# A change to a kernel

A Trainium2 kernel in Tile for eight cores. Each change is traced through the code before it is run; then its result is given, and at the end why.

## The inputs

From the reference program:

~~~python
kernel_name = 'mk_adaln_d1_jaxref_r4_969ac7'
_drawn_inputs = setup_float32
def setup_float32(seed: int=0):
    np.random.seed(seed)
    _w = jnp.asarray
    def _L0_attn_setup():
        import jax, jax.numpy as jnp
        import numpy as np
        HIDDEN = 512
        NUM_HEADS = 16
        HEAD_DIM = HIDDEN // NUM_HEADS
        RANK = 64
        BATCH = 1
        SEQ = 512
        key = jax.random.key(0)
        k1, k2, k3, k4, k5 = jax.random.split(key, 5)
        s_in = 0.02
        return {'hidden_states': jax.random.normal(k1, (BATCH, SEQ, HIDDEN), jnp.float32), 'Wq': jax.random.normal(k2, (RANK, HIDDEN), jnp.float32) * s_in, 'Wk': jax.random.normal(k3, (RANK, HIDDEN), jnp.float32) * s_in, 'Wv': jax.random.normal(k4, (HIDDEN, HIDDEN), jnp.float32) * s_in, 'Wo': jax.random.normal(k5, (HIDDEN, HIDDEN), jnp.float32) * s_in}
    _L0_attn_in = _L0_attn_setup()
    def _L0_ffn_setup():
        import math
        import jax, jax.numpy as jnp
        import numpy as np
        DIM = 512
        RANK = 8
        B, T = (4, 1024)
        def _orthogonal(key, n):
            a = jax.random.normal(key, (n, n), dtype=jnp.float32)
            q, r = jnp.linalg.qr(a)
            q = q * jnp.sign(jnp.diagonal(r))[None, :]
            return q
        key = jax.random.key(0)
        kx, kf = jax.random.split(key)
        x = jax.random.normal(kx, (B, T, DIM), dtype=jnp.float32)
        fkeys = jax.random.split(kf, RANK)
        factors = jnp.stack([_orthogonal(fkeys[r], DIM) * (r + 1) ** (-0.5) for r in range(RANK)])
        bias = jnp.zeros((DIM,), dtype=jnp.float32)
        return {'x': x, 'factors': factors, 'bias': bias}
    _L0_ffn_in = _L0_ffn_setup()
    _L0_c = _w((lambda *s: np.random.randn(*s).astype(np.float32) * 0.05)(4, 512))
    _L0_wmod = _w((lambda *s: np.random.randn(*s).astype(np.float32) * 0.05)(512, 6 * 512) * 512 ** (-0.5))
    _d = {'L0_attn_hidden_states': _L0_attn_in['hidden_states'], 'L0_attn_Wq': _L0_attn_in['Wq'], 'L0_attn_Wk': _L0_attn_in['Wk'], 'L0_attn_Wv': _L0_attn_in['Wv'], 'L0_attn_Wo': _L0_attn_in['Wo'], 'L0_ffn_factors': _L0_ffn_in['factors'], 'L0_ffn_bias': _L0_ffn_in['bias'], 'L0_c': _L0_c, 'L0_wmod': _L0_wmod}
    _x0 = _d['L0_attn_hidden_states']
    _d['L0_attn_hidden_states'] = jax.random.normal(jax.random.fold_in(jax.random.key(0), 1), (4, 1024, 512), dtype=_x0.dtype)
    del _x0
    return _d
def setup_float32(seed=0):
    import zlib
    import numpy as np
    out = dict(_drawn_inputs(seed))
    spreads = {'L0_ffn_bias': (0.0, 0.877)}
    factors = {'L0_attn_Wq': 7.96, 'L0_attn_Wk': 7.449, 'L0_attn_Wv': 7.243, 'L0_attn_Wo': 7.234}
    for name, (base, spread) in spreads.items():
        noise = np.random.default_rng([zlib.crc32(name.encode()), seed]).standard_normal(out[name].shape)
        drawn = base * np.exp(spread * noise) if base else spread * noise
        out[name] = jnp.asarray(drawn.astype(out[name].dtype))
    for name, factor in factors.items():
        out[name] = (out[name] * factor).astype(out[name].dtype)
    return out
def setup_inputs():
    return {k: jnp.asarray(v).astype(jnp.bfloat16) for k, v in setup_float32(0).items()}
~~~

## The kernel

This version passes the check below. Lines that stand in the diff are not repeated here, as marked.

~~~python
from concourse import bass, mybir
from concourse.libnrt import (
    PhysicalAddress,
    get_dma_mask_from_physical,
    logical_to_physical_core_id,
)
from concourse.kernels.custom_comms.operand import DstId, remote_transfer
from concourse.masks import make_identity
F32 = mybir.dt.float32
BF16 = mybir.dt.bfloat16
F16 = mybir.dt.float16
ALU = mybir.AluOpType
ACTF = mybir.ActivationFunctionType
ET = mybir.EngineType
AX = mybir.AxisListType
P = 128
D = 512
EPS = 1e-5
MAX_SCALE = 64.0
def input_shard_spec():
# ... lines 21 to 28 stand in the diff
    def __init__(self, arm):
        self.arm = arm
        self.rank = arm.logical % 8
        self.first = arm.logical - self.rank
    def phys(self, rank):
        return logical_to_physical_core_id(self.first + rank, self.arm.node_id_4)
    def mask(self, rank):
        return get_dma_mask_from_physical(self.arm.pa.phys, self.phys(rank))
    def mask_between(self, src, dst):
        return get_dma_mask_from_physical(self.phys(src), self.phys(dst))
# ... lines 39 to 51 stand in the diff
def arms(tc, engines):
    for arm in tc.SwitchCoreId(engines, n=256):
# ... lines 54 to 418 stand in the diff
~~~

## The check

Each version is built for the chip and then run in the instruction-level simulator with its race detector on. The run must end, and the outputs must be finite and agree with the reference within bounds. A version can fail by a data race, a semaphore race, a deadlock, NaN or inf, wrong values, a read of memory that it has not written, or a refusal by the build. The simulator fills memory that was never written with NaN and refuses most reads of bytes that still belong to an earlier tile. Tile gives a tile its slot at its first write; tiles of one tag take their slots in the order in which the code first writes them, while other ready work may be reordered; a deadlock over slots is found when the kernel is built.

## Change 1, to the kernel above

~~~diff
--- before.py
+++ after.py
@@ -21,8 +21,8 @@
     cores = ("core_a", "core_b", "hbm")
     return {
         "L0_attn_hidden_states": (("core_a", "core_b"), "hbm", None),
-        "L0_attn_Wv": (None, cores),
-        "L0_ffn_factors": (None, cores, None),
+        "L0_attn_Wo": (("core_b", "hbm"), None),
+        "L0_ffn_factors": (None, ("core_b", "hbm"), None),
         "L0_wmod": (None, cores),
     }
 class Route:
@@ -39,13 +39,15 @@
     def dst(self, rank):
         pa = PhysicalAddress.from_phys(self.phys(rank))
         return DstId(rid=pa.rid, pnc=pa.pnc)
-    def all_masks(self):
+    def die_masks(self):
+        first = self.rank - self.rank % 4
         taken, res = 0, {}
-        order = sorted(range(8), key=lambda k: (bin(self.mask(k)).count("1"), k))
-        for k in order:
+        for k in sorted(
+            range(first, first + 4), key=lambda k: (bin(self.mask(k)).count("1"), k)
+        ):
             free = self.mask(k) & ~taken
-            mine = [e for e in range(16) if free >> e & 1][:2]
-            assert len(mine) == 2
+            mine = [e for e in range(16) if free >> e & 1][:4]
+            assert len(mine) == 4
             res[k] = sum(1 << e for e in mine)
             taken |= res[k]
         return res
@@ -54,365 +56,452 @@
         yield Route(arm)
 def kernel(tc, ins, outs):
     nc = tc.nc
-    x_in = ins["L0_attn_hidden_states"]
-    out = outs[0]
     with (
         tc.sbuf_pool(name="const", bufs=1) as cp,
         tc.sbuf_pool(name="work", bufs=2) as wp,
-        tc.psum_pool(name="ps_s", bufs=1) as ps_s,
-        tc.psum_pool(name="ps_t", bufs=1) as ps_t,
-        tc.psum_pool(name="ps_m", bufs=4) as ps_m,
+        tc.psum_pool(name="ps", bufs=1) as pp,
+        tc.manual_schedule(
+            engines={ET.PE, ET.Activation, ET.DVE, ET.Pool, ET.SP}
+        ),
     ):
-        def misc(shape, dt, name):
-            return ps_m.tile(shape, dt, name=name, tag="misc")
-        x_sb = cp.tile([P, 4, D], BF16, name="x_sb")
-        c_sb = cp.tile([4, D], BF16, name="c_sb")
-        wm_sb = cp.tile([P, 4, 384], BF16, name="wm_sb")
-        wqk_sb = cp.tile([P, D], BF16, name="wqk_sb")
-        wo_sb = cp.tile([P, 4, D], BF16, name="wo_sb")
-        wv_sb = cp.tile([P, 4, 64], BF16, name="wv_sb")
-        f_sb = cp.tile([P, 4, D], BF16, name="f_sb")
-        bias_sb = cp.tile([1, D], BF16, name="bias_sb")
-        nc.scalar.dma_start(out=c_sb[:], in_=ins["L0_c"][:, :])
-        nc.scalar.dma_start(
-            out=wm_sb[:], in_=ins["L0_wmod"][:, :].rearrange("(t p) c -> p t c", p=P)
-        )
-        for t in range(4):
-            nc.sync.dma_start(out=x_sb[:, t, :], in_=x_in[0, t * P : (t + 1) * P, :])
-        nc.sync.dma_start(
-            out=wo_sb[:], in_=ins["L0_attn_Wo"][:, :].rearrange("(t p) f -> p t f", p=P)
-        )
-        nc.sync.dma_start(
-            out=wv_sb[:], in_=ins["L0_attn_Wv"][:, :].rearrange("(t p) d -> p t d", p=P)
-        )
-        nc.sync.dma_start(out=wqk_sb[0:64, :], in_=ins["L0_attn_Wq"][:, :])
-        nc.sync.dma_start(out=wqk_sb[64:128, :], in_=ins["L0_attn_Wk"][:, :])
-        fr = ins["L0_ffn_factors"][:, :, :].rearrange("(g h) d e -> h d g e", h=2)
+        build(tc, nc, ins, outs[0], cp, wp, pp)
+def build(tc, nc, ins, out, cp, wp, pp):
+    def ps(tag, shape, dt, name):
+        return pp.tile(shape, dt, name=name, tag=tag)
+    def sb(shape, dt, name):
+        return cp.tile(shape, dt, name=name)
+    c_sb = sb([4, D], BF16, "c_sb")
+    x_sb = sb([P, 4, D], BF16, "x_sb")
+    wm_sb = sb([P, 4, 384], BF16, "wm_sb")
+    wqk_sb = sb([P, D], BF16, "wqk_sb")
+    wo_sb = sb([P, D], BF16, "wo_sb")
+    wv_sb = sb([P, 4, D], BF16, "wv_sb")
+    f_sb = sb([P, 8, D], BF16, "f_sb")
+    bias_sb = sb([1, D], BF16, "bias_sb")
+    x_in = ins["L0_attn_hidden_states"]
+    nc.scalar.dma_start(out=c_sb[:], in_=ins["L0_c"][:, :])
+    nc.sync.dma_start(out=x_sb[:, 0, :], in_=x_in[0, 0:P, :])
+    nc.sync.dma_start(
+        out=wm_sb[:], in_=ins["L0_wmod"][:, :].rearrange("(t p) c -> p t c", p=P)
+    )
+    for t in range(1, 4):
+        nc.sync.dma_start(out=x_sb[:, t, :], in_=x_in[0, t * P : (t + 1) * P, :])
+    nc.sync.dma_start(out=wqk_sb[0:64, :], in_=ins["L0_attn_Wq"][:, :])
+    nc.sync.dma_start(out=wqk_sb[64:128, :], in_=ins["L0_attn_Wk"][:, :])
+    nc.sync.dma_start(out=wo_sb[:], in_=ins["L0_attn_Wo"][:, :])
+    nc.sync.dma_start(
+        out=wv_sb[:], in_=ins["L0_attn_Wv"][:, :].rearrange("(t p) d -> p t d", p=P)
+    )
+    nc.sync.dma_start(
+        out=f_sb[:], in_=ins["L0_ffn_factors"][:, :, :].rearrange("r d e -> d r e")
+    )
+    nc.sync.dma_start(out=bias_sb[:], in_=ins["L0_ffn_bias"][:].unsqueeze(0))
+    id_b = sb([P, P], BF16, "id_b")
+    id_h = sb([P, P], F16, "id_h")
+    ones_row = sb([1, P], F16, "ones_row")
+    ones_col = sb([P, 1], BF16, "ones_col")
+    wake = sb([1, 1], F32, "wake")
+    make_identity(nc, id_b[:])
+    nc.vector.memset(wake[:], 0.0)
+    nc.vector.memset(ones_row[:], 1.0)
+    nc.vector.memset(ones_col[:], 1.0)
+    nc.scalar.activation(wake[:], wake[:], ACTF.Exp)
+    nc.vector.tensor_copy(id_h[:], id_b[:])
+    mrow = sb([1, 3072], F16, "mrow")
+    grow = sb([1, 3072], F16, "grow")
+    wvo = sb([P, 4, 4, P], BF16, "wvo")
+    fsum = sb([P, 4, D], BF16, "fsum")
+    ka = [sb([65, D], F16, f"ka{h}") for h in range(2)]
+    vp = [sb([P, 4, D], BF16, f"vp{h}") for h in range(2)]
+    recv = sb([P, 8, 4, D], BF16, "recv")
+    qa = sb([65, D], F16, "qa")
+    shared = [mrow, grow, wvo, fsum, ka[1], vp[1], recv]
+    with tc.collective(
+        replica_groups=[list(range(8))], shared_outs=[s[:] for s in shared], sems=13
+    ) as cc:
+        s_mod, s_g, s_wvo, s_f, s_k = cc.sems[0:5]
+        s_v = cc.sems[5:9]
+        s_o = cc.sems[9:13]
+        ct_ps = ps("r", [P, 4, 4], BF16, "ct_ps")
+        for t in range(4):
+            nc.tensor.transpose(
+                ct_ps[:, t, :], c_sb[:, t * P : (t + 1) * P], id_b[0:4, 0:4]
+            )
+        ce = sb([P, 4, 4], F32, "ce")
+        sct = sb([P, 4, 4, 2], BF16, "sct")
+        nc.scalar.activation(ce[:], ct_ps[:], ACTF.Exp, scale=-1.0)
+        st = sb([P, 4, 6], F32, "st")
+        ag = sb([P, 4, 2], F32, "ag")
+        rstd = sb([P, 4], F32, "rstd")
+        xn = sb([P, 4, D], F16, "xn")
+        xt = sb([P, 4, D], F16, "xt")
+        def stats(t):
+            nc.vector.bn_stats(st[:, t, :], x_sb[:, t, :])
+            nc.vector.bn_aggr(ag[:, t, :], st[:, t, :])
+        def rsq(sl):
+            nc.gpsimd.tensor_scalar(
+                out=rstd[:, sl], in0=ag[:, sl, 1], scalar1=EPS, scalar2=-0.5,
+                op0=ALU.add, op1=ALU.pow,
+            )
+        def norm(t):
+            nc.vector.tensor_scalar(
+                out=xn[:, t, :], in0=x_sb[:, t, :], scalar1=ag[:, t, 0:1],
+                scalar2=rstd[:, t : t + 1], op0=ALU.subtract, op1=ALU.mult,
+            )
+        def xpose(t, tag):
+            tp = ps(tag, [P, 4, P], F16, f"tp{t}")
+            for dt in range(4):
+                nc.tensor.transpose(tp[:, dt, :], xn[:, t, dt * P : (dt + 1) * P], id_h[:])
+            o = xt[:, :, t * P : (t + 1) * P]
+            if t % 2:
+                nc.vector.tensor_copy(o, tp[:])
+            else:
+                nc.scalar.copy(o, tp[:])
+        stats(0)
+        nc.vector.tensor_scalar_add(ce[:], ce[:], 1.0)
+        nc.vector.reciprocal(ce[:], ce[:])
+        for k in range(2):
+            nc.vector.tensor_tensor(out=sct[:, :, :, k], in0=ct_ps[:], in1=ce[:], op=ALU.mult)
+        m_ps = ps("y", [8, 384], F32, "m_ps")
+        for t in range(4):
+            nc.tensor.matmul(
+                m_ps[:], lhsT=sct[:, t, :, :].rearrange("p b k -> p (b k)"),
+                rhs=wm_sb[:, t, :], start=t == 0, stop=t == 3,
+            )
+        stats(1)
+        rsq(slice(0, 2))
+        stats(2)
+        mv = sb([8, 384], F16, "mv")
+        nc.scalar.copy(mv[:], m_ps[:])
+        inc = cc.remote_dma_broadcast_einops(
+            mrow[:], mv[:], remote_sem=s_mod, rearrange="R S c -> S () (R c)"
+        )
+        cc.wait_inc(s_mod, inc, acquire=[mrow[:]])
+        norm(0)
+        norm(1)
+        stats(3)
+        rsq(slice(2, 4))
+        ma = sb([8, 384], F32, "ma")
+        ms = sb([8, 384], F32, "ms")
+        mg = sb([8, 384], F16, "mg")
+        nc.scalar.activation(ma[:], m_ps[:], ACTF.Abs, scale=2.0)
+        xpose(0, "s")
+        xpose(1, "t")
+        wqkt = sb([P, 4, P], BF16, "wqkt")
+        wq_ps = ps("r", [P, 4, P], BF16, "wq_ps")
+        for t in range(4):
+            nc.tensor.transpose(wq_ps[:, t, :], wqk_sb[:, t * P : (t + 1) * P], id_b[:])
+        nc.scalar.copy(wqkt[:], wq_ps[:])
+        norm(2)
+        norm(3)
+        xpose(2, "o")
+        xpose(3, "x")
+        nc.vector.tensor_scalar(
+            out=ms[:], in0=m_ps[:], scalar1=0.0, scalar2=-0.5, op0=ALU.is_ge, op1=ALU.add
+        )
+        nc.vector.scalar_tensor_tensor(
+            out=mg[:], in0=ma[:], scalar=0.5, in1=ms[:], op0=ALU.max, op1=ALU.mult
+        )
+        inc = cc.remote_dma_broadcast_einops(
+            grow[:], mg[:], remote_sem=s_g, rearrange="R S c -> S () (R c)"
+        )
+        cc.wait_inc(s_g, inc, acquire=[grow[:]])
+        wot = sb([P, 4, P], BF16, "wot")
+        wot_ps = ps("r", [P, 4, P], BF16, "wot_ps")
+        for ft in range(4):
+            nc.tensor.transpose(wot_ps[:, ft, :], wo_sb[:, ft * P : (ft + 1) * P], id_b[:])
+        nc.scalar.copy(wot[:], wot_ps[:])
+        wvo_ps = ps("y", [P, 4, P], F32, "wvo_ps")
+        for dt in range(4):
+            for ft in range(4):
+                nc.tensor.matmul(
+                    wvo_ps[:, dt, :], lhsT=wv_sb[:, ft, dt * P : (dt + 1) * P],
+                    rhs=wot[:, ft, :], start=ft == 0, stop=ft == 3,
+                )
+        wvo_my = sb([P, 4, P], BF16, "wvo_my")
+        nc.scalar.copy(wvo_my[:], wvo_ps[:])
+        for rt in arms(tc, [ET.Pool]):
+            masks = rt.die_masks()
+            cc.remote_dma_fused(
+                [
+                    remote_transfer(
+                        dst_ids=[rt.dst(k)], dma_engine_mask=masks[k], remote_sem=s_wvo.sem,
+                        src=wvo_my[:], dst=wvo[:, rt.rank % 4, :, :],
+                    )
+                    for k in masks
+                ]
+            )
+        cc.wait_inc(s_wvo, 16, acquire=[wvo[:]])
+        one = ones_row[0:1, 0:1]
+        mc_ps = ps("r", [P, 4, 4], F32, "mc_ps")
+        for k, ch in enumerate((1, 4, 0, 3)):
+            for t in range(4):
+                o = ch * D + t * P
+                nc.tensor.matmul(
+                    mc_ps[:, k, t : t + 1], lhsT=mrow[0:1, o : o + P], rhs=one,
+                    start=True, stop=True,
+                )
+        mcol = sb([P, 4, 4], F32, "mcol")
+        msh = sb([P, 2, 4], F16, "msh")
+        nc.vector.tensor_scalar_add(mcol[:, 0:2, :], mc_ps[:, 0:2, :], 1.0)
+        nc.vector.tensor_copy(msh[:], mc_ps[:, 2:4, :])
+        nc.vector.tensor_copy(mcol[:, 2:4, :], mc_ps[:, 2:4, :])
+        wqm = sb([P, 4, P], F16, "wqm")
+        nc.vector.tensor_tensor(
+            out=wqm[:], in0=wqkt[:], in1=mcol[:, 0, :].unsqueeze(2).to_broadcast([P, 4, P]),
+            op=ALU.mult,
+        )
+        qb_ps = ps("r", [P, 1], F32, "qb_ps")
+        for t in range(4):
+            nc.tensor.matmul(
+                qb_ps[:], lhsT=wqkt[:, t, :], rhs=msh[:, 0, t : t + 1], start=t == 0, stop=t == 3
+            )
+        qb = sb([P, 1], F32, "qb")
+        nc.vector.tensor_copy(qb[:], qb_ps[:])
+        qk_ps = ps("y", [P, D], F32, "qk_ps")
+        for dt in range(4):
+            nc.tensor.matmul(
+                qk_ps[:], lhsT=wqm[:, dt, :], rhs=xt[:, dt, :], start=dt == 0, stop=dt == 3
+            )
+        ht = sb([P, 4, D], F16, "ht")
+        def mod(dt):
+            nc.vector.tensor_scalar(
+                out=ht[:, dt, :], in0=xt[:, dt, :], scalar1=mcol[:, 0, dt : dt + 1],
+                scalar2=mcol[:, 2, dt : dt + 1], op0=ALU.mult, op1=ALU.add,
+            )
+        mod(0)
+        mod(1)
+        nc.scalar.activation(
+            ka[0][0:64, :], qk_ps[64:128, :], ACTF.Identity, bias=qb[64:128, :]
+        )
+        nc.vector.tensor_scalar(
+            out=qa[0:64, :], in0=qk_ps[0:64, :], scalar1=qb[0:64, :], scalar2=None, op0=ALU.add
+        )
+        for rt in arms(tc, [ET.Pool]):
+            peer = rt.rank ^ 1
+            cc.remote_dma_fused(
+                [
+                    remote_transfer(
+                        dst_ids=[rt.dst(peer)], dma_engine_mask=rt.mask(peer),
+                        remote_sem=s_k.sem, src=ka[0][0:64, :], dst=ka[1][0:64, :],
+                    )
+                ]
+            )
+        cc.wait_inc(s_k, 16, acquire=[ka[1][0:64, :]])
+        mod(2)
+        mod(3)
+        g_bc = []
+        for k, ch in ((0, 2), (1, 5)):
+            g_ps = ps("r" if k else "x", [P, D], F32, f"g_ps{k}")
+            nc.tensor.matmul(
+                g_ps[:], lhsT=ones_row[:], rhs=grow[0:1, ch * D : (ch + 1) * D],
+                start=True, stop=True,
+            )
+            g = sb([P, D], BF16, f"g_bc{k}")
+            nc.scalar.copy(g[:], g_ps[:])
+            g_bc.append(g)
         for h in range(2):
-            nc.sync.dma_start(out=f_sb[h * 64 : (h + 1) * 64, :, :], in_=fr[h])
-        nc.sync.dma_start(out=bias_sb[:], in_=ins["L0_ffn_bias"][:].unsqueeze(0))
-        id_b = cp.tile([P, P], BF16, name="id_b")
-        id_h = cp.tile([P, P], F16, name="id_h")
-        id2 = cp.tile([P, 64], BF16, name="id2")
-        make_identity(nc, id_b[:])
-        nc.vector.tensor_copy(id_h[:], id_b[:])
-        nc.vector.tensor_copy(id2[0:64, :], id_b[0:64, 0:64])
-        nc.vector.tensor_copy(id2[64:128, :], id_b[64:128, 64:128])
-        ones_row = cp.tile([1, P], F16, name="ones_row")
-        nc.vector.memset(ones_row[:], 1.0)
-        ones_col = cp.tile([P, 1], BF16, name="ones_col")
-        nc.vector.memset(ones_col[:], 1.0)
-        mhalf = cp.tile([P, 4], F32, name="mhalf")
-        nc.vector.memset(mhalf[:], -0.5)
-        mrow = cp.tile([1, 3, 3072], F16, name="mrow")
-        wvo = cp.tile([P, 4, D], BF16, name="wvo")
-        fsum = cp.tile([P, 4, D], BF16, name="fsum")
-        ka = [cp.tile([66, D], F16, name=f"ka{h}") for h in range(2)]
-        vp = [cp.tile([P, 4, D], BF16, name=f"vp{h}") for h in range(2)]
-        recv = cp.tile([P, 8, 4, D], BF16, name="recv")
-        qa = cp.tile([66, D], F16, name="qa")
-        for h in range(2):
-            nc.vector.memset(ka[h][64:66, :], MAX_SCALE)
-        shared = [mrow, wvo, fsum, ka[1], vp[1], recv]
-        with tc.collective(
-            replica_groups=[list(range(8))], shared_outs=[s[:] for s in shared], sems=12
-        ) as cc:
-            s_mod, s_wvo, s_f, s_k = cc.sems[0:4]
-            s_v = cc.sems[4:8]
-            s_o = cc.sems[8:12]
-            ct_ps = misc([P, 4, 4], BF16, "ct_ps")
-            for t in range(4):
-                nc.tensor.transpose(
-                    ct_ps[:, t, :], c_sb[:, t * P : (t + 1) * P], id_b[0:4, 0:4]
-                )
-            ce = cp.tile([P, 4, 4], F32, name="ce")
-            nc.scalar.activation(ce[:], ct_ps[:], ACTF.Exp, scale=-1.0)
-            nc.vector.tensor_scalar_add(ce[:], ce[:], 1.0)
-            nc.vector.reciprocal(ce[:], ce[:])
-            sct = cp.tile([P, 4, 4, 2], BF16, name="sct")
-            for k in range(2):
-                nc.vector.tensor_tensor(
-                    out=sct[:, :, :, k], in0=ct_ps[:], in1=ce[:], op=ALU.mult
-                )
-            m_ps = misc([8, 384], F32, "m_ps")
-            for t in range(4):
-                nc.tensor.matmul(
-                    m_ps[:],
-                    lhsT=sct[:, t, :, :].rearrange("p b k -> p (b k)"),
-                    rhs=wm_sb[:, t, :],
-                    start=t == 0,
-                    stop=t == 3,
-                )
-            mv = cp.tile([8, 3, 384], F16, name="mv")
-            ma = cp.tile([8, 384], F32, name="ma")
-            ms = cp.tile([8, 384], F32, name="ms")
-            nc.scalar.copy(mv[:, 0, :], m_ps[:])
-            nc.vector.tensor_scalar_add(mv[:, 1, :], m_ps[:], 1.0)
-            nc.scalar.activation(ma[:], m_ps[:], ACTF.Abs, scale=2.0)
-            nc.vector.tensor_scalar(
-                out=ms[:], in0=m_ps[:], scalar1=0.0, scalar2=-0.5, op0=ALU.is_ge, op1=ALU.add
-            )
+            nc.scalar.activation(
+                ka[h][64:65, :], g_bc[0][64:65, :], ACTF.Copy, bias=MAX_SCALE, scale=0.0
+            )
+        s_t, pts, x2s, x2bs, rinvs, rs2s, h2s = {}, {}, {}, {}, {}, {}, {}
+        nms = {}
+        def scores(i):
+            s_ps = ps("s", [P, 2, D], F32, f"s_ps{i}")
+            for h in range(2):
+                nc.tensor.matmul(
+                    s_ps[:, h, :], lhsT=qa[0:64, i * P : (i + 1) * P], rhs=ka[h][0:64, :],
+                    start=True, stop=True,
+                )
+            nm = wp.tile([P, 1], BF16, name="nm")
+            nc.vector.tensor_reduce(out=nm[:], in_=s_ps[:], axis=AX.XY, op=ALU.max, negate=True)
+            nms[i] = nm
+        def probs(i):
+            isl = slice(i * P, (i + 1) * P)
+            mt_ps = ps("x", [1, P], BF16, f"mt_ps{i}")
+            nc.tensor.transpose(mt_ps[:], nms[i][:], id_b[:])
+            nc.scalar.mul(qa[64:65, isl], mt_ps[:], 1.0 / MAX_SCALE)
+            t_ps = ps("t", [P, 8, P], F32, f"t_ps{i}")
+            for jt in range(8):
+                nc.tensor.matmul(
+                    t_ps[:, jt, :], lhsT=ka[jt // 4][:, (jt % 4) * P : (jt % 4 + 1) * P],
+                    rhs=qa[:, isl], start=True, stop=True,
+                )
+            pt = wp.tile([P, 8, P], BF16, name="pt")
+            nc.scalar.activation(pt[:], t_ps[:], ACTF.Exp)
+            pts[i] = pt
+        o_t, r_t = {}, {}
+        def attend(i, half):
+            if half == 0:
+                o_t[i] = ps("o", [P, D], F32, f"o_ps{i}")
+                r_t[i] = ps("r", [P, 1], F32, f"r_ps{i}")
+            for jt in range(half * 4, half * 4 + 4):
+                nc.tensor.matmul(
+                    r_t[i][:], lhsT=pts[i][:, jt, :], rhs=ones_col[:], start=jt == 0, stop=jt == 7
+                )
+                nc.tensor.matmul(
+                    o_t[i][:], lhsT=pts[i][:, jt, :], rhs=vp[jt // 4][:, jt % 4, :],
+                    start=jt == 0, stop=jt == 7,
+                )
+        def resid(i):
+            rinv = wp.tile([P, 1], F32, name="rinv")
+            nc.vector.reciprocal(rinv[:], r_t[i][:])
+            x2 = wp.tile([P, D], F16, name="x2")
             nc.vector.scalar_tensor_tensor(
-                out=mv[:, 2, :], in0=ma[:], scalar=0.5, in1=ms[:], op0=ALU.max, op1=ALU.mult
-            )
-            inc = cc.remote_dma_broadcast_einops(
-                mrow[:], mv[:], remote_sem=s_mod, rearrange="R S v c -> S () v (R c)"
-            )
-            cc.wait_inc(s_mod, inc, acquire=[mrow[:]])
-            one = ones_row[0:1, 0:1]
-            mc_ps = misc([P, 4, 4], F32, "mc_ps")
-            for k, (v, ch) in enumerate([(1, 1), (0, 0), (1, 4), (0, 3)]):
-                for t in range(4):
-                    o = ch * D + t * P
-                    nc.tensor.matmul(
-                        mc_ps[:, k, t : t + 1], lhsT=mrow[0:1, v, o : o + P], rhs=one,
-                        start=True, stop=True,
-                    )
-            mcol = cp.tile([P, 4, 4], F32, name="mcol")
-            nc.vector.tensor_copy(mcol[:], mc_ps[:])
-            sbh = cp.tile([P, 4], F16, name="sbh")
-            nc.vector.tensor_copy(sbh[:], mc_ps[:, 3, :])
-            ga_ps = misc([P, D], F32, "ga_ps")
-            nc.tensor.matmul(
-                ga_ps[:], lhsT=ones_row[:], rhs=mrow[0:1, 2, 2 * D : 3 * D], start=True, stop=True
-            )
-            ga_bc = cp.tile([P, D], BF16, name="ga_bc")
-            nc.scalar.copy(ga_bc[:], ga_ps[:])
-            gb_ps = misc([P, D], F32, "gb_ps")
-            nc.tensor.matmul(
-                gb_ps[:], lhsT=ones_row[:], rhs=mrow[0:1, 2, 5 * D : 6 * D], start=True, stop=True
-            )
-            gb_bc = cp.tile([P, D], BF16, name="gb_bc")
-            nc.scalar.copy(gb_bc[:], gb_ps[:])
-            wot = cp.tile([P, 4, D], BF16, name="wot")
-            for ft in range(4):
-                tp = misc([P, D], BF16, "tp")
-                for et in range(4):
-                    nc.tensor.transpose(
-                        tp[:, et * P : (et + 1) * P], wo_sb[:, et, ft * P : (ft + 1) * P], id_b[:]
-                    )
-                nc.any.tensor_copy(wot[:, ft, :], tp[:])
-            wvo_ps = misc([64, D], F32, "wvo_ps")
-            for ft in range(4):
-                nc.tensor.matmul(
-                    wvo_ps[:], lhsT=wv_sb[:, ft, :], rhs=wot[:, ft, :], start=ft == 0, stop=ft == 3
-                )
-            wvo_my = cp.tile([64, D], BF16, name="wvo_my")
-            nc.any.tensor_copy(wvo_my[:], wvo_ps[:])
-            f_ps = misc([64, D], F32, "f_ps")
-            for g in range(4):
-                nc.tensor.matmul(
-                    f_ps[:], lhsT=id2[:], rhs=f_sb[:, g, :], start=g == 0, stop=g == 3
-                )
-            f_my = cp.tile([64, D], BF16, name="f_my")
-            nc.scalar.mul(f_my[:], f_ps[:], 8.0 ** -0.5)
-            for rt in arms(tc, [ET.Pool]):
-                masks = rt.all_masks()
-                lo = (rt.rank % 2) * 64
-                for src, dst, sem in ((wvo_my, wvo, s_wvo), (f_my, fsum, s_f)):
+                out=x2[:], in0=o_t[i][:], scalar=rinv[:], in1=x_sb[:, i, :],
+                op0=ALU.mult, op1=ALU.add,
+            )
+            x2s[i] = x2
+        def stats2(i):
+            st2 = wp.tile([P, 6], F32, name="st2")
+            ag2 = wp.tile([P, 2], F32, name="ag2")
+            rs2 = wp.tile([P, 1], F32, name="rs2")
+            nc.vector.bn_stats(st2[:], x2s[i][:])
+            nc.vector.bn_aggr(ag2[:], st2[:])
+            nc.gpsimd.tensor_scalar(
+                out=rs2[:], in0=ag2[:, 1:2], scalar1=EPS, scalar2=-0.5, op0=ALU.add, op1=ALU.pow
+            )
+            x2b = wp.tile([P, D], F32, name="x2b")
+            nc.gpsimd.tensor_tensor(out=x2b[:], in0=x2s[i][:], in1=b1_bc[:], op=ALU.add)
+            rs2s[i], x2bs[i] = rs2, x2b
+        def turn(i):
+            t2 = ps("x", [P, 4, P], F16, f"t2_{i}")
+            for dt in range(4):
+                nc.tensor.transpose(t2[:, dt, :], x2s[i][:, dt * P : (dt + 1) * P], id_h[:])
+            h2 = wp.tile([P, 4, P], F16, name="h2")
+            nc.scalar.copy(h2[:], t2[:])
+            h2s[i] = h2
+        outr = out[:, :, :].rearrange("b (h t p) d -> (b h) t p d", h=2, t=4)
+        def ffn(i):
+            y_ps = ps("y", [P, D], F32, f"y_ps{i}")
+            for dt in range(4):
+                nc.tensor.matmul(
+                    y_ps[:], lhsT=h2s[i][:, dt, :], rhs=fc[:, dt, :], start=dt == 0, stop=dt == 3
+                )
+            ot = sb([P, D], BF16, f"ot{i}")
+            nc.vector.scalar_tensor_tensor(
+                out=ot[:], in0=y_ps[:], scalar=rs2s[i][:], in1=x2bs[i][:],
+                op0=ALU.mult, op1=ALU.add,
+            )
+            for rt in arms(tc, [ET.Pool, ET.SP]):
+                if rt.rank:
                     cc.remote_dma_fused(
                         [
                             remote_transfer(
-                                dst_ids=[rt.dst(k)],
-                                dma_engine_mask=masks[k],
-                                remote_sem=sem.sem,
-                                src=src[:],
-                                dst=dst[lo : lo + 64, rt.rank // 2, :],
+                                dst_ids=[rt.dst(0)], dma_engine_mask=rt.mask(0),
+                                remote_sem=s_o[i].sem, src=ot[:], dst=recv[:, rt.rank, i, :],
                             )
-                            for k in range(8)
                         ]
                     )
-            cc.wait_inc(s_wvo, 16, acquire=[wvo[:]])
-            cc.wait_inc(s_f, 16, acquire=[fsum[:]])
-            wg = cp.tile([P, 4, D], BF16, name="wg")
+                else:
+                    n = sum(bin(rt.mask_between(s, 0)).count("1") for s in range(1, 8))
+                    cc.wait_inc(s_o[i], n, acquire=[recv[:, 1:, i, :]])
+                    nc.sync.dma_start(out=outr[0, i], in_=ot[:])
+                    nc.sync.dma_start(
+                        out=outr[1:, i].rearrange("r p d -> p r d"), in_=recv[:, 1:, i, :]
+                    )
+        def values(t):
+            v_ps = ps("o" if t % 2 else "y", [P, 4, P], F32, f"v_ps{t}")
+            for dt in range(4):
+                nc.tensor.matmul(
+                    v_ps[:], lhsT=ht[:, dt, t * P : (t + 1) * P], rhs=wvo[:, :, dt, :],
+                    start=dt == 0, stop=dt == 3,
+                )
+            nc.vector.tensor_tensor(
+                out=vp[0][:, t, :], in0=v_ps[:].rearrange("p a b -> p (a b)"), in1=g_bc[0][:],
+                op=ALU.mult,
+            )
+        values(0)
+        scores(0)
+        values(1)
+        probs(0)
+        values(2)
+        values(3)
+        for rt in arms(tc, [ET.Pool]):
+            peer = rt.rank ^ 1
             for t in range(4):
-                nc.vector.tensor_tensor(
-                    out=wg[:, t, :], in0=wvo[:, t, :], in1=ga_bc[:], op=ALU.mult
-                )
-            st = cp.tile([P, 4, 6], F32, name="st")
-            ag = cp.tile([P, 4, 2], F32, name="ag")
-            ve = cp.tile([P, 4], F32, name="ve")
-            rstd = cp.tile([P, 4], F32, name="rstd")
-            xn = cp.tile([P, 4, D], F16, name="xn")
-            for t in range(4):
-                nc.vector.bn_stats(st[:, t, :], x_sb[:, t, :])
-                nc.vector.bn_aggr(ag[:, t, :], st[:, t, :])
-            nc.vector.tensor_scalar_add(ve[:], ag[:, :, 1], EPS)
-            nc.gpsimd.tensor_tensor(out=rstd[:], in0=ve[:], in1=mhalf[:], op=ALU.pow)
-            for t in range(4):
-                nc.vector.tensor_scalar(
-                    out=xn[:, t, :], in0=x_sb[:, t, :], scalar1=ag[:, t, 0:1],
-                    scalar2=rstd[:, t : t + 1], op0=ALU.subtract, op1=ALU.mult,
-                )
-            ht = cp.tile([P, 4, D], F16, name="ht")
-            for dt in range(4):
-                tp = misc([P, D], F16, "tph")
-                for t in range(4):
-                    nc.tensor.transpose(
-                        tp[:, t * P : (t + 1) * P], xn[:, t, dt * P : (dt + 1) * P], id_h[:]
-                    )
-                if dt % 2:
-                    nc.vector.tensor_scalar(
-                        out=ht[:, dt, :], in0=tp[:], scalar1=mcol[:, 0, dt : dt + 1],
-                        scalar2=mcol[:, 1, dt : dt + 1], op0=ALU.mult, op1=ALU.add,
-                    )
-                else:
-                    nc.scalar.activation(
-                        ht[:, dt, :], tp[:], ACTF.Identity,
-                        bias=mcol[:, 1, dt : dt + 1], scale=mcol[:, 0, dt : dt + 1],
-                    )
-            wqkt = cp.tile([P, 4, P], BF16, name="wqkt")
-            wq_ps = misc([P, 4, P], BF16, "wq_ps")
-            for t in range(4):
-                nc.tensor.transpose(wq_ps[:, t, :], wqk_sb[:, t * P : (t + 1) * P], id_b[:])
-            nc.any.tensor_copy(wqkt[:], wq_ps[:])
-            qk_ps = misc([P, D], F32, "qk_ps")
-            for dt in range(4):
-                nc.tensor.matmul(
-                    qk_ps[:], lhsT=wqkt[:, dt, :], rhs=ht[:, dt, :], start=dt == 0, stop=dt == 3
-                )
-            nc.scalar.copy(ka[0][0:64, :], qk_ps[64:128, :])
-            nc.vector.tensor_copy(qa[0:64, :], qk_ps[0:64, :])
-            for rt in arms(tc, [ET.Pool]):
-                peer = rt.rank ^ 1
                 cc.remote_dma_fused(
                     [
                         remote_transfer(
                             dst_ids=[rt.dst(peer)], dma_engine_mask=rt.mask(peer),
-                            remote_sem=s_k.sem, src=ka[0][0:64, :], dst=ka[1][0:64, :],
+                            remote_sem=s_v[t].sem, src=vp[0][:, t, :], dst=vp[1][:, t, :],
                         )
                     ]
                 )
-            cc.wait_inc(s_k, 16, acquire=[ka[1][:]])
-            for t in range(4):
-                v_ps = misc([P, D], F32, "v_ps")
-                for dt in range(4):
-                    nc.tensor.matmul(
-                        v_ps[:], lhsT=ht[:, dt, t * P : (t + 1) * P], rhs=wg[:, dt, :],
-                        start=dt == 0, stop=dt == 3,
+        for t in range(4):
+            cc.wait_inc(s_v[t], 16, acquire=[vp[1][:, t, :]])
+        scores(1)
+        f_ps = ps("y", [P, D], F32, "f_ps")
+        for g in range(8):
+            nc.tensor.matmul(f_ps[:], lhsT=id_b[:], rhs=f_sb[:, g, :], start=g == 0, stop=g == 7)
+        f_my = sb([P, D], BF16, "f_my")
+        nc.scalar.mul(f_my[:], f_ps[:], 8.0 ** -0.5)
+        for rt in arms(tc, [ET.Pool]):
+            masks = rt.die_masks()
+            cc.remote_dma_fused(
+                [
+                    remote_transfer(
+                        dst_ids=[rt.dst(k)], dma_engine_mask=masks[k], remote_sem=s_f.sem,
+                        src=f_my[:], dst=fsum[:, rt.rank % 4, :],
                     )
-                nc.any.tensor_copy(vp[0][:, t, :], v_ps[:])
-            for rt in arms(tc, [ET.Pool]):
-                peer = rt.rank ^ 1
-                for t in range(4):
-                    cc.remote_dma_fused(
-                        [
-                            remote_transfer(
-                                dst_ids=[rt.dst(peer)], dma_engine_mask=rt.mask(peer),
-                                remote_sem=s_v[t].sem, src=vp[0][:, t, :], dst=vp[1][:, t, :],
-                            )
-                        ]
-                    )
-            for t in range(4):
-                cc.wait_inc(s_v[t], 16, acquire=[vp[1][:, t, :]])
-            fg = cp.tile([P, 4, D], BF16, name="fg")
-            fgc = cp.tile([P, 4, D], BF16, name="fgc")
-            for t in range(4):
-                nc.vector.tensor_tensor(
-                    out=fg[:, t, :], in0=fsum[:, t, :], in1=gb_bc[:], op=ALU.mult
-                )
-                nc.vector.tensor_scalar(
-                    out=fgc[:, t, :], in0=fg[:, t, :], scalar1=mcol[:, 2, t : t + 1],
-                    scalar2=None, op0=ALU.mult,
-                )
-            b_ps = misc([1, D], F32, "b_ps")
-            for t in range(4):
-                nc.tensor.matmul(
-                    b_ps[:], lhsT=sbh[:, t : t + 1], rhs=fg[:, t, :], start=t == 0, stop=t == 3
-                )
-            b0 = cp.tile([1, D], F32, name="b0")
-            b1 = cp.tile([1, D], F16, name="b1")
-            nc.vector.tensor_tensor(out=b0[:], in0=bias_sb[:], in1=mrow[0:1, 2, 5 * D : 6 * D], op=ALU.mult)
-            nc.vector.tensor_tensor(out=b1[:], in0=b_ps[:], in1=b0[:], op=ALU.add)
-            outr = out[:, :, :].rearrange("b (h t p) d -> (b h) t p d", h=2, t=4)
-            for i in range(4):
-                isl = slice(i * P, (i + 1) * P)
-                s_ps = ps_s.tile([P, 2, D], F32, name="s_ps")
-                for h in range(2):
-                    nc.tensor.matmul(
-                        s_ps[:, h, :], lhsT=qa[0:64, isl], rhs=ka[h][0:64, :], start=True, stop=True
-                    )
-                nm = wp.tile([P, 1], F32, name="nm")
-                nc.vector.tensor_reduce(
-                    out=nm[:], in_=s_ps[:], axis=AX.XY, op=ALU.max, negate=True
-                )
-                mp = wp.tile([P, 2], F16, name="mp")
-                nc.vector.tensor_scalar(
-                    out=mp[:, 0:1], in0=nm[:], scalar1=1.0 / MAX_SCALE, scalar2=None, op0=ALU.mult
-                )
-                nc.vector.scalar_tensor_tensor(
-                    out=mp[:, 1:2], in0=nm[:], scalar=1.0 / MAX_SCALE, in1=mp[:, 0:1],
-                    op0=ALU.mult, op1=ALU.subtract,
-                )
-                mt_ps = misc([2, P], F16, "mt_ps")
-                nc.tensor.transpose(mt_ps[:], mp[:], id_h[:])
-                nc.vector.tensor_copy(qa[64:66, isl], mt_ps[:])
-                t_ps = ps_t.tile([P, 8, P], F32, name="t_ps")
-                for jt in range(8):
-                    nc.tensor.matmul(
-                        t_ps[:, jt, :], lhsT=ka[jt // 4][:, (jt % 4) * P : (jt % 4 + 1) * P],
-                        rhs=qa[:, isl], start=True, stop=True,
-                    )
-                pt = wp.tile([P, 8, P], BF16, name="pt")
-                nc.scalar.activation(pt[:], t_ps[:], ACTF.Exp)
-                o_ps = misc([P, D], F32, "o_ps")
-                r_ps = misc([P, 1], F32, "r_ps")
-                for jt in range(8):
-                    nc.tensor.matmul(
-                        o_ps[:], lhsT=pt[:, jt, :], rhs=vp[jt // 4][:, jt % 4, :],
-                        start=jt == 0, stop=jt == 7,
-                    )
-                    nc.tensor.matmul(
-                        r_ps[:], lhsT=pt[:, jt, :], rhs=ones_col[:], start=jt == 0, stop=jt == 7
-                    )
-                rinv = wp.tile([P, 1], F32, name="rinv")
-                nc.vector.reciprocal(rinv[:], r_ps[:])
-                x2 = wp.tile([P, D], F32, name="x2")
-                nc.vector.scalar_tensor_tensor(
-                    out=x2[:], in0=o_ps[:], scalar=rinv[:], in1=x_sb[:, i, :],
-                    op0=ALU.mult, op1=ALU.add,
-                )
-                st2 = wp.tile([P, 6], F32, name="st2")
-                ag2 = wp.tile([P, 2], F32, name="ag2")
-                ve2 = wp.tile([P, 1], F32, name="ve2")
-                rs2 = wp.tile([P, 1], F32, name="rs2")
-                nc.vector.bn_stats(st2[:], x2[:])
-                nc.vector.bn_aggr(ag2[:], st2[:])
-                nc.vector.tensor_scalar_add(ve2[:], ag2[:, 1:2], EPS)
-                nc.gpsimd.tensor_tensor(out=rs2[:], in0=ve2[:], in1=mhalf[:, 0:1], op=ALU.pow)
-                xn2 = wp.tile([P, D], BF16, name="xn2")
-                nc.vector.tensor_scalar(
-                    out=xn2[:], in0=x2[:], scalar1=ag2[:, 0:1], scalar2=rs2[:],
-                    op0=ALU.subtract, op1=ALU.mult,
-                )
-                t2 = misc([P, 4, P], BF16, "t2")
-                for dt in range(4):
-                    nc.tensor.transpose(t2[:, dt, :], xn2[:, dt * P : (dt + 1) * P], id_b[:])
-                h2 = wp.tile([P, 4, P], BF16, name="h2")
-                nc.any.tensor_copy(h2[:], t2[:])
-                y_ps = misc([P, D], F32, "y_ps")
-                for dt in range(4):
-                    nc.tensor.matmul(
-                        y_ps[:], lhsT=h2[:, dt, :], rhs=fgc[:, dt, :], start=dt == 0, stop=False
-                    )
-                nc.tensor.matmul(y_ps[:], lhsT=ones_row[:], rhs=b1[:], start=False, stop=True)
-                ot = cp.tile([P, D], BF16, name=f"ot{i}")
-                nc.vector.tensor_tensor(out=ot[:], in0=y_ps[:], in1=x2[:], op=ALU.add)
-                for rt in arms(tc, [ET.Pool, ET.SP]):
-                    if rt.rank:
-                        cc.remote_dma_fused(
-                            [
-                                remote_transfer(
-                                    dst_ids=[rt.dst(0)], dma_engine_mask=rt.mask(0),
-                                    remote_sem=s_o[i].sem, src=ot[:], dst=recv[:, rt.rank, i, :],
-                                )
-                            ]
-                        )
-                    else:
-                        n = sum(bin(rt.mask_between(s, 0)).count("1") for s in range(1, 8))
-                        cc.wait_entry_barrier(synchronizes=[recv[:]])
-                        cc.wait_inc(s_o[i], n, acquire=[recv[:, 1:, i, :]])
-                        nc.sync.dma_start(out=outr[0, i], in_=ot[:])
-                        nc.sync.dma_start(
-                            out=outr[1:, i].rearrange("r p d -> p r d"), in_=recv[:, 1:, i, :]
-                        )
+                    for k in masks
+                ]
+            )
+        cc.wait_inc(s_f, 16, acquire=[fsum[:]])
+        cbm = sb([P, 4, P], F16, "cbm")
+        sbm = sb([P, 4, P], F16, "sbm")
+        nc.scalar.mul(
+            cbm[:], mcol[:, 1, :].unsqueeze(2).to_broadcast([P, 4, P]), 1.0 / D
+        )
+        nc.scalar.copy(sbm[:], mcol[:, 3, :].unsqueeze(2).to_broadcast([P, 4, P]))
+        attend(0, 0)
+        probs(1)
+        attend(0, 1)
+        resid(0)
+        scores(2)
+        fg = sb([P, 4, D], BF16, "fg")
+        fc = sb([P, 4, D], BF16, "fc")
+        b1_bc = sb([P, D], F32, "b1_bc")
+        nc.vector.tensor_tensor(
+            out=fg[:], in0=fsum[:], in1=g_bc[1][:].unsqueeze(1).to_broadcast([P, 4, D]),
+            op=ALU.mult,
+        )
+        cm_ps = ps("y", [P, D], F32, "cm_ps")
+        for t in range(4):
+            nc.tensor.matmul(
+                cm_ps[:], lhsT=cbm[:, t, :], rhs=fg[:, t, :], start=t == 0, stop=t == 3
+            )
+        for t in range(4):
+            nc.vector.scalar_tensor_tensor(
+                out=fc[:, t, :], in0=fg[:, t, :], scalar=mcol[:, 1, t : t + 1], in1=cm_ps[:],
+                op0=ALU.mult, op1=ALU.subtract,
+            )
+        b_ps = ps("y", [P, D], F32, "b_ps")
+        for t in range(4):
+            nc.tensor.matmul(b_ps[:], lhsT=sbm[:, t, :], rhs=fsum[:, t, :], start=t == 0, stop=False)
+        nc.tensor.matmul(b_ps[:], lhsT=ones_row[:], rhs=bias_sb[:], start=False, stop=True)
+        nc.vector.tensor_tensor(out=b1_bc[:], in0=b_ps[:], in1=g_bc[1][:], op=ALU.mult)
+        stats2(0)
+        attend(1, 0)
+        turn(0)
+        probs(2)
+        attend(1, 1)
+        resid(1)
+        stats2(1)
+        scores(3)
+        ffn(0)
+        attend(2, 0)
+        turn(1)
+        probs(3)
+        attend(2, 1)
+        resid(2)
+        stats2(2)
+        ffn(1)
+        attend(3, 0)
+        turn(2)
+        attend(3, 1)
+        resid(3)
+        stats2(3)
+        ffn(2)
+        turn(3)
+        ffn(3)
~~~

### Trace

1. The hunks, in diff order.
- `input_shard_spec`: `L0_attn_Wv` is no longer sharded, `L0_attn_Wo` is cut by rows and `L0_ffn_factors` by d, both four ways over `("core_b", "hbm")`.
- `all_masks` becomes `die_masks`: four destinations, four engines each.
- `kernel`: pools become one PSUM pool with `bufs=1` and tags r, y, s, t, o, x. `manual_schedule` covers five engines.
- Loads and constants: `wo_sb` [P,D], `wv_sb` [P,4,D], `f_sb` [P,8,D]. The `MAX_SCALE` memset, `id2` and `mhalf` go.
- Shared buffers: `mrow` and `grow` are separate, `wvo` is [P,4,4,P], `ka` and `qa` have 65 rows, and there are 13 semaphores.
- Math: modulation is folded into `wqm`/`qb`, the max is one bf16 row, and the second norm's mean is folded into `fc`.
- Order: attention, FFN and exchanges are interleaved by hand. `wait_entry_barrier(synchronizes=[recv[:]])` goes.

2. PSUM space. r holds at most 2 KiB (`g_ps1`, [P,512] F32): 1 bank. y, o and x take 1 bank each. s has [P,2,512] F32 = 4 KiB: 2 banks. t has [P,8,128] F32 = 4 KiB: 2 banks. The sum is 8 of 8 banks.

3. Shards against slots. The output view `(b h)` gives rank = 4·core_a + 2·core_b + hbm, so the four-way shard index is `rank % 4`. Rank 6 holds Wo rows 256..383 and writes `wvo[:, 2, :, :]`. The product is `wv_sb[f, dt]`ᵀ · `wot[f, e]`, giving [d, e] with dt in the free dimension. `values` reads `wvo[:, :, dt, :]`, so column a·128+b is e. Factors: `f_sb` is [d, r, e], summed through `id_b`, and rank 6 fills `fsum[:, 2, :]`, d rows 256..383. Every slot is filled by ranks of the same group of four.

4. Counts. Do `s_wvo` and `s_f` reach 16? Each rank receives from four senders, itself included, with four engine bits each: 4·4 = 16, matching `cc.wait_inc(s_wvo, 16, ...)`. `s_k` and `s_v[t]` each get one full `rt.mask(peer)`, as before, and the names take 5+4+4 = 13 semaphores. `assert len(mine) == 4` depends on the unseen route table. It needs four routes within the group to give four disjoint engines each. The earlier assertion proves only two each, so this stays a small build risk.

5. Modulation. `mc_ps` order is channels 1, 4, 0, 3. `mcol[:, 0:2]` gets +1, so index 0 is 1+scale_a, 1 is 1+scale_f, 2 is shift_a, 3 is shift_f. `wqm` scales each d row of `wqkt`, and `qb` sums `wqkt`·shift_a. Together they equal the projection of the modulated rows. `qb[64:128]` starts on the same partition as `qk_ps[64:128]`. `ht` is still formed by `mod(dt)` for all four dt before `values(0)`.

6. Does the missing low half of the max hurt? `nm` is bf16, so for a maximum near 400 the error is at most 1. Row 64 of `qa` gets nm/64, exact in F16 at that size, and row 64 of `ka` is 64.0. The same shift enters every key of a query, so numerator and row sum share it; the largest exponential is about e. The shift cancels in `resid`.

7. Who writes row 64? `ka[h][64:65, :]` is written by `ACTF.Copy` with scale 0 and bias 64 from `g_bc[0][64:65, :]`, which is finite and already written. It precedes `probs(0)`. For h=1 the peer writes only `ka[1][0:64, :]`, disjoint bytes, and the acquire names those rows alone. `qa[64:65, isl]` is written in `probs(i)` before the `t_ps` matmuls that read 65 rows. `scores` uses rows 0..63 only. No unwritten read.

8. The FFN algebra. `cm_ps` sums (1+s_d)/512 · fg[d,e], the column mean of (1+s)·fg, on every partition. `fc` subtracts it, so `x2 @ fc` equals (x2 − mean) @ ((1+s)·fg). `ot` = y·rstd + x2 + (shift·fsum + bias)·gate, as before. cbm near 0.002 is a normal F16 value. `fc` in bf16 loses a little mean cancellation, but row means of x2 are modest.

9. PSUM groups. `wvo_ps` runs four accumulation groups in one bank, but each finishes its four ft steps before the next start; the Trainium skill (PSUM page) says a start clears bits, not data. `attend` interleaves `r_t` and `o_t`, in different banks. Between the halves PE writes only x and t (`probs` and `turn`). The open partial sums survive.

10. Slot cycles, with program order fixed on each engine.
- y: m, wvo, qk, v0, v2, f, cm, b, y0..y3. Each predecessor's last reader stands earlier: `ms` before `wvo_ps`, the `fc` ops before `b_ps`.
- o: tp2, v1, v3, o0, then o1 after `resid(0)`. r: `g_ps1` is copied before `r_t[0]`, and `resid(0)` precedes `r_t[1]`.
- x: tp3, g0, mt0, mt1, t2_0, mt2, t2_1, mt3, each evacuated before the next.
- Work slots of two: x2 of trip 2 reuses trip 0's, whose readers `turn(0)` and `stats2(0)` are issued earlier. rs2 and x2b of trip 2 come after `ffn(0)`, those of trip 3 after `ffn(1)`; `h2` of trip 2 comes after `ffn(0)`.
No slot waits on a later instruction.

11. Cross-core waits. Each core sends before it waits, for mod, gate, wvo, k, v and f. In `ffn(0)` rank 0 waits for the others' `ot`; the others need nothing more from rank 0 by then, since its f, k and v sends precede. No cycle.

12. Does dropping the entry barrier open a race on `recv`? Nothing local writes or reads `recv` before `cc.wait_inc(s_o[i], n, acquire=[recv[:, 1:, i, :]])`, and the output DMA reads slots 1..7 only, slot 0 coming from `ot`. Each slot (rank, i) has one writer, and each i its own semaphore. `recv` stays in `shared_outs`; the collective's own entry handling is not printed. By the printed accesses the wait suffices.

13. Operand legality. Pool instructions (`rsq`, `stats2`) touch only SBUF. Each DVE op takes at most one PSUM tensor: `fc` has `cm_ps`, `values` has `v_ps`, `resid` has `o_t`. Transposes keep input dtype. `nm` as a bf16 max reduction rounds one selected value rather than a sum; whether the builder objects is unprinted. SBUF is about 110 to 150 KiB a partition, far below 208.

14. Weighing. No certain fault appears. The residual risks are the four-engine assertion, the builder's view of the bf16 maximum, and the dropped barrier. The riskiest new access is the remote fill of `recv` without the barrier, closed by `cc.wait_inc(s_o[i], n, acquire=[recv[:, 1:, i, :]])`. The forecast is that the version passes.

Verdict before the run: it passes the check (chance of passing: 73 in 100).

### Result

The version was refused by the build.

~~~text
AssertionError: tensor_scalar on nc.gpsimd: op0=add and op1=pow must each be one of bypass, add, subtract, mult, max, min, is_equal, is_gt, is_ge, is_le, is_lt, the Pool engine's TENSOR_SCALAR op set (neuron-cc: NCC_IXCG966 "Instruction engine check failed (Pool)"; a bit-vector op pair is a Vector-engine-only form there, NCC_IBIR766). not_equal and the bit-vector ops run on nc.vector.tensor_scalar; divide, pow, mod and abs_max on neither engine's tensor_scalar
~~~

## Trying a fix

The message refuses `tensor_scalar` on `nc.gpsimd` with op0=add and op1=pow: add is in the Pool engine's set, pow is not, and pow is allowed on neither engine's `tensor_scalar`. Change 1 brought this form in twice, in `rsq` and in `stats2`, where the version before added `EPS` with `nc.vector.tensor_scalar_add` and raised the sum with `nc.gpsimd.tensor_tensor(..., op=ALU.pow)` against a -0.5 tile, `mhalf`, that the change deleted. A repair has to supply (variance + `EPS`) to the power -0.5 without pow in a `tensor_scalar`. Moving the calls to `nc.vector` would be refused too. The two-step form built and passed before, so both places return to it, with `mhalf` and a tile for the sum, while the rest of the change stays.

~~~diff
--- before.py
+++ after.py
@@ -106,4 +106,6 @@
     nc.vector.memset(ones_row[:], 1.0)
     nc.vector.memset(ones_col[:], 1.0)
+    mhalf = sb([P, 4], F32, "mhalf")
+    nc.vector.memset(mhalf[:], -0.5)
     nc.scalar.activation(wake[:], wake[:], ACTF.Exp)
     nc.vector.tensor_copy(id_h[:], id_b[:])
@@ -133,4 +135,5 @@
         st = sb([P, 4, 6], F32, "st")
         ag = sb([P, 4, 2], F32, "ag")
+        ve = sb([P, 4], F32, "ve")
         rstd = sb([P, 4], F32, "rstd")
         xn = sb([P, 4, D], F16, "xn")
@@ -140,7 +143,7 @@
             nc.vector.bn_aggr(ag[:, t, :], st[:, t, :])
         def rsq(sl):
-            nc.gpsimd.tensor_scalar(
-                out=rstd[:, sl], in0=ag[:, sl, 1], scalar1=EPS, scalar2=-0.5,
-                op0=ALU.add, op1=ALU.pow,
+            nc.vector.tensor_scalar_add(ve[:, sl], ag[:, sl, 1], EPS)
+            nc.gpsimd.tensor_tensor(
+                out=rstd[:, sl], in0=ve[:, sl], in1=mhalf[:, sl], op=ALU.pow
             )
         def norm(t):
@@ -356,10 +359,10 @@
             st2 = wp.tile([P, 6], F32, name="st2")
             ag2 = wp.tile([P, 2], F32, name="ag2")
+            ve2 = wp.tile([P, 1], F32, name="ve2")
             rs2 = wp.tile([P, 1], F32, name="rs2")
             nc.vector.bn_stats(st2[:], x2s[i][:])
             nc.vector.bn_aggr(ag2[:], st2[:])
-            nc.gpsimd.tensor_scalar(
-                out=rs2[:], in0=ag2[:, 1:2], scalar1=EPS, scalar2=-0.5, op0=ALU.add, op1=ALU.pow
-            )
+            nc.vector.tensor_scalar_add(ve2[:], ag2[:, 1:2], EPS)
+            nc.gpsimd.tensor_tensor(out=rs2[:], in0=ve2[:], in1=mhalf[:, 0:1], op=ALU.pow)
             x2b = wp.tile([P, D], F32, name="x2b")
             nc.gpsimd.tensor_tensor(out=x2b[:], in0=x2s[i][:], in1=b1_bc[:], op=ALU.add)
~~~

Both refused forms are gone, and the pow form that replaces them stood in the passing kernel. The new tiles are a few bytes a partition. `ve2` of trip 2 reuses the slot of trip 0, whose only reader is issued earlier, so no slot cycle arises. The build stopped at the first such call, so a later refusal may still be hidden: the bf16 maximum, the four-engine assertion, or the dropped entry barrier on `recv`. Those keep the forecast moderate, on the side of passing. Chance of passing: 64 in 100.

The patched version passed the check.

The run confirms that both pow sites now build and that nothing behind them fails the check: the bf16 maximum, the four-engine assertion and the absent entry barrier all passed. It did not test either hunk alone, and the patched version was not run on a chip. The patch cures the fault for the check. It gives up only the fused Pool instruction, which becomes a Vector add and a Pool `tensor_tensor` at each site.

## Why change 1 failed

The rule that decides comes from the message: the builder tests each op of a Pool `tensor_scalar` separately, so a legal first op does not excuse the second. Before the change these lines were protected by their form, with the add and the power in two instructions. The message names no call; the first one traced is likely `rsq(slice(0, 2))`, which the code reaches before any `stats2`.

On a chip. The build refuses this version, so no program exists and nothing reaches a chip.

The trace in hindsight. Step 13 went wrong. It says "Pool instructions (`rsq`, `stats2`) touch only SBUF" and closes the legality of the Pool instructions on the memory alone, leaving their ops unchecked. Step 1 had even listed that `mhalf` goes, without asking what it had fed. The diff showed the warning: the removed lines kept `pow` in a `tensor_tensor`, with the add on Vector, although a fused form would have been shorter. The op set itself is printed in the message, after the trace was made.

Step 14's "No certain fault appears" is false by the same gap. It named the four-engine assertion, the bf16 maximum and the dropped barrier as the risks. None is a fault the check met: the repair touches none of them and the patched version passed.

Step 10's x chain omits the `t2` of trips 2 and 3, the last two users, which close likewise.

To carry over. When a change fuses two operations into one `tensor_scalar` or moves them to Pool, check each of `op0` and `op1` against that instruction's op set on that engine; `pow` accepted in a Pool `tensor_tensor` says nothing about `tensor_scalar`.
